# A change to a kernel

A Trainium2 kernel in raw Bass. Each change is traced through the code before it is run; then its result is given, and at the end why.

## The inputs

From the reference program:

~~~python
kernel_name = 'mk_gnn_preln_d4_gnn_r64_5a35c5'
~~~

The reference program's inputs, by name, type and shape:

~~~text
x: float32 [10000, 512]
src: int32 [5000]
dst: int32 [5000]
edge_attr_128: float32 [5000, 128]
edge_type_8: int32 [5000]
edge_weight: float32 [5000]
L0_gnn_W1: float32 [640, 1280]
L0_gnn_b1: float32 [1280]
L0_gnn_W2: float32 [1280, 1280]
L0_gnn_b2: float32 [1280]
L0_gnn_W3: float32 [1792, 640]
L0_gnn_b3: float32 [640]
L0_gnn_W4: float32 [640, 512]
L0_gnn_b4: float32 [512]
L1_gnn_W: float32 [512, 512]
L1_gnn_a_src: float32 [8, 64]
L1_gnn_a_dst: float32 [8, 64]
L1_gnn_et_emb: float32 [8, 8]
L1_gnn_ln_gamma: float32 [512]
L1_gnn_ln_beta: float32 [512]
L2_gnn_W: float32 [512, 512]
L2_gnn_b: float32 [512]
L3_gnn_W_gcn: float32 [512, 128]
L3_gnn_b_gcn: float32 [128]
L3_gnn_W_fc: float32 [512, 128]
L3_gnn_b_fc: float32 [512]
~~~

## The kernel

This version passes the check below. Parts that the changes do not touch are left out, as marked.

~~~python
import concourse.bass as bass
from concourse import mybir
from contextlib import ExitStack
F32 = mybir.dt.float32
F32R = mybir.dt.float32r
# ... lines 6 to 11 stand in the diff
NODES = 10000
EDGES = 5000
F = 512
FE = 128
IN = F + FE
HID = 2 * IN
KF = F // P
KI = IN // P
KH = HID // P
HEADS = 8
HD = F // HEADS
GW = F // 2
HALF = IN // 2
GROUP = 4
NEW = P - 1
ET = 40
EG = ET // GROUP
ER = EG // 2
NT = 80
NG = NT // GROUP
NR = NG // 2
ROWS_E = ET * P
# ... lines 34 to 38 left out
FAR = 1.0e6
# ... lines 40 to 46 left out
def over(ap, shape):
    return ap.broadcast_to(shape)
def layer_norm_stats(dve, rows, st, steps, base, var_ready):
    for i, row in enumerate(rows):
        dve.bn_stats(st["raw"][:, i, :], row).then_inc(steps, 1)
    dve.wait_ge(steps, base + len(rows))
    dve.sem_inc(st["go"], 1)
    for i in range(len(rows)):
        dve.bn_aggr(st["mv"][:, i, :], st["raw"][:, i, :]).then_inc(var_ready, 1)
def layer_norm_std(act, st, eps):
    return act.activation(st["std"][:, :], st["mv"][:, :, 1], ACT.Sqrt, bias=eps[:, 0:1])
def layer_norm_scale(dve, st, steps, base, norm_ready, times=None):
    dve.reciprocal(st["rstd"][:, :], st["std"][:, :]).then_inc(steps, 1)
# ... lines 60 to 65 left out
def relu_norm(act, out, x, st, i):
    return act.activation(out, x, ACT.Relu, bias=st["shift"][:, i:i + 1], scale=st["rstd"][:, i:i + 1])
class Core:
    def __init__(self, nc):
        self.nc = nc
        self.whole = ExitStack()
# ... lines 72 to 77 stand in the diff
    def sem(self, name):
# ... lines 79 to 84 stand in the diff
    def stats(self, stack, name):
        return {"go": self.sem(name + "_lngo"), "raw": self.sb(stack, name + "_raw", [P, 2 * GROUP, 6]),
                "mv": self.sb(stack, name + "_mv", [P, 2 * GROUP, 2]),
                "std": self.sb(stack, name + "_std", [P, 2 * GROUP]),
                "rstd": self.sb(stack, name + "_rstd", [P, 2 * GROUP]),
                "shift": self.sb(stack, name + "_shift", [P, 2 * GROUP])}
def split_on_act(act, raw, hi, loaded, count, hi_done):
    act.wait_ge(loaded, count)
    act.copy(hi, raw).then_inc(hi_done, 1)
def split_on_dve(dve, raw, hi, lo, hi_done, count, lo_done):
    dve.wait_ge(hi_done, count)
    dve.tensor_tensor(lo, raw, hi.bitcast(F32), ALU.subtract).then_inc(lo_done, 1)
def three(pe, out, a, b, first, last):
    (ah, al), (bh, bl) = a, b
    pe.matmul(out, ah, bh, start=first, stop=False)
    pe.matmul(out, ah, bl, start=False, stop=False)
# ... lines 101 to 108 stand in the diff
    onehot_ready, hist_read, hist_done = sem("a_onehot"), sem("a_hist_read"), sem("a_hist")
    count_ready, root_ready = sem("a_count"), sem("a_root")
# ... lines 111 to 119 stand in the diff
        wgt = sb("wgt", [P, ET])
        emb = sb("emb", [P, HEADS * HEADS])
# ... lines 122 to 145 stand in the diff
        b2c = sb("b2c", [P, KH])
        b2h, b2l = sb("b2h", [P, KH, P], F32R), sb("b2l", [P, KH, P], F32R)
        hist = core.ps(st, "a_hist_ps", [P, 2, 512])
        fold = core.ps(st, "a_fold_ps", [P, 4, 512])
        c2p = core.ps(st, "a_c2_ps", [P, 2, 512])
        by_block = lambda ap: ap.rearrange("p (k n) -> p k n", n=IN)
        X8 = l0["X"][:, :, :, :].rearrange("p b j f -> p (b j) f")
        W3raw = by_block(raw[:, :])
        W3h = by_block(l0["W1h"][:, :, :].rearrange("p k n -> p (k n)"))
        W3l = by_block(l0["W1l"][:, :, :].rearrange("p k n -> p (k n)"))
        W1raw = raw[:, :].rearrange("p (k n) -> p k n", n=HID)
        def blocks(engine, body):
            with engine.Fori(0, KH // 2 - 1) as it:
                for b in range(2):
                    body(it, b, True)
            body(KH // 2 - 1, 0, True)
            body(KH // 2 - 1, 1, False)
        assert 2 * (KH // 2 - 1) == 2 * GROUP
        with nc.Block() as block:
            @block.sync
            def _(sp):
# ... lines 167 to 213 stand in the diff
                    act.wait_ge(fold_ready, it * 2 + (b + 1))
                    for h in range(2):
                        act.copy(l0["W23h"][:, it * 2 + b, h * HALF:(h + 1) * HALF],
                                 fold[:, 2 * b + h, 0:HALF]).then_inc(fold_hi, 1)
                with act.Fori(0, KH // 2 - 1) as it:
                    for b in range(2):
                        body(it, b, True)
                act.wait_ge(var_ready, 2 * GROUP)
                layer_norm_std(act, stt, keep["eps"]).then_inc(std_ready, 1)
                body(KH // 2 - 1, 0, True)
# ... lines 224 to 236 stand in the diff
                pool.iota(slot_i[:, :], [[P, ET]], base=1, channel_multiplier=1).then_inc(iota_ready, 1)
                pool.iota(first_i[:, :], [[1, ET]], base=ROWS_E + 1, channel_multiplier=0).then_inc(iota_ready, 1)
                pool.memset(zeros[:, :], 0.0).then_inc(zero_ready, 1)
                pool.memset(ones[:, :], 1.0).then_inc(ones_ready, 1)
                pool.memset(keep["ident"][:, :], 1.0).then_inc(ident_ready, 1)
# ... lines 242 to 244 left out
                pool.memset(keep["rows"][:, ROWS_E:], 0).then_inc(zero_ready, 1)
                pool.wait_ge(idx_loaded, 16 * 7)
                pool.sem_inc(go, 1)
                for i, x in enumerate(tiles(l0["X"])):
                    pool.indirect_dma_start(x, None, a["x"][:, :], bass.IndirectOffsetOnAxis(keep["src"][:, i:i + 1], 0),
                                            bounds_check=NODES - 1, oob_is_err=False).then_inc(x_loaded, 16)
            @block.vector
            def _(dve):
                n = 0
                def step(ins):
                    nonlocal n
# ... lines 256 to 265 stand in the diff
                for k, ids in enumerate((src_i, dst_i)):
                    step(dve.tensor_scalar(hl[:, 2 * k, :], ids[:, :], 2, 127, ALU.logical_shift_right, ALU.bitwise_and))
                    step(dve.tensor_scalar(within[:, :], ids[:, :], GROUP - 1, None, ALU.bitwise_and))
# ... lines 269 to 322 stand in the diff
                        step(dve.memset(fac, 1.0))
                    for k in types:
                        step(dve.tensor_scalar(pick[:, :], typ_i[:, :], float(k), None, ALU.is_equal))
                        step(dve.tensor_tensor(term[:, :, :], over(pick[:, :].unsqueeze(2), [P, ET, HEADS]),
                                               over(emb[:, k * HEADS:(k + 1) * HEADS].unsqueeze(1), [P, ET, HEADS]), ALU.mult))
# ... lines 328 to 335 stand in the diff
                dve.wait_ge(ln_step, 2 * GROUP)
                for i in range(2 * GROUP):
# ... lines 338 to 396 stand in the diff
                        pe.wait_ge(w3_lo, k // 2 + 1)
                    for h in range(2):
                        w = slice(h * HALF, (h + 1) * HALF)
                        mm = three(pe, c2p[:, h, 0:HALF], (b2h[:, k, :], b2l[:, k, :]), (W3h[:, k, w], W3l[:, k, w]),
                                   k == 0, k == KH - 1)
                mm.then_inc(c2_ready, 1)
                pe.wait_ge(ends_ready, 1)
# ... lines 404 to 412 stand in the diff
def layer0_edges(nc, core, a, keep, l0, T0):
    sem = core.sem
    idx_staged, go = sem("b_idx"), sem("b_go")
    x_loaded = [sem("b_x0"), sem("b_x1")]
    attr_loaded = [sem("b_attr0"), sem("b_attr1")]
    dve_init = sem("b_init")
    ln_step, var_ready, std_ready, norm_ready, h_ready = (sem("b_" + n) for n in ("lnstep", "var", "std", "norm", "h"))
# ... lines 420 to 427 left out
    with ExitStack() as st:
        sb = lambda n, s, d=F32: core.sb(st, "b_" + n, s, d)
        X = l0["X"]
        attr = sb("attr", [P, 2, GROUP, FE])
        idx = sb("idx", [P, 2 * GROUP], I32)
        stt = core.stats(st, "b")
# ... lines 434 to 448 left out
        with nc.Block() as block:
            @block.gpsimd
            def _(pool):
                with pool.Fori(0, ER) as r:
                    pool.tensor_copy(idx[:, :], keep["src"][:, bass.ds(r * (2 * GROUP) + 2 * GROUP, 2 * GROUP)]).then_inc(idx_staged, 1)
                    pool.wait_ge(idx_staged, r + 1)
                    pool.wait_ge(tp_ready, r * (2 * KI) + 2 * KI)
                    pool.sem_inc(go, 1)
                    for i in range(2 * GROUP):
                        pool.indirect_dma_start(X[:, i // GROUP, i % GROUP, :], None, a["x"][:, :],
                                                bass.IndirectOffsetOnAxis(idx[:, i:i + 1], 0),
                                                bounds_check=NODES - 1, oob_is_err=False).then_inc(x_loaded[i // GROUP], 16)
# ... lines 461 to 479 left out
            def _(act):
                def root(r):
# ... lines 482 to 608 left out
            def _(pe):
                def transpose(r, b, chunks):
                    for c in chunks:
# ... lines 612 to 617 left out
                        for j in range(GROUP):
                            rows = X[:, b, j, c * P:(c + 1) * P] if c < KF else attr[:, b, j, :]
# ... lines 620 to 680 left out
def layer0_nodes(nc, core, a, keep, T0, x1):
    sem = core.sem
    w3_loaded, w_loaded, w_hi, w_lo, init = sem("c_w3"), sem("c_w"), sem("c_whi"), sem("c_wlo"), sem("c_init")
    x_loaded = [sem("c_x0"), sem("c_x1")]
# ... lines 685 to 687 left out
    ln_step, var_ready, std_ready, norm_ready, h_ready = (sem("c_" + n) for n in ("lnstep", "var", "std", "norm", "h"))
# ... lines 689 to 694 left out
    GT = 2 * GROUP
    with ExitStack() as st:
        sb = lambda n, s, d=F32: core.sb(st, "c_" + n, s, d)
        X = sb("X", [P, 2, GROUP, F])
        XB = sb("XB", [P, 2, GROUP, XV])
        G = sb("G", [P, 2, GROUP, IN])
        idx = sb("idx", [P, GT], I32)
        stt = core.stats(st, "c")
        one = core.stats(st, "c1")
        hTh, hTl = sb("hTh", [P, 2, KF, GROUP * P], F32R), sb("hTl", [P, 2, KF, GROUP * P], F32R)
        U = sb("U", [P, 2, GROUP, IN])
        R = sb("R", [P, 2, GROUP * P])
        zh, zl = sb("zh", [P, 2, KI, GROUP * P], F32R), sb("zl", [P, 2, KI, GROUP * P], F32R)
        W3h, W3l = sb("W3h", [P, KF, IN], F32R), sb("W3l", [P, KF, IN], F32R)
# ... lines 709 to 713 left out
        W3raw = U[:, 0, :, :]
# ... lines 715 to 781 left out
                    pool.tensor_copy(idx[:, :], keep["slot"][:, bass.ds(r * GT, GT)]).then_inc(idx_staged, 1)
# ... lines 783 to 1001 left out
def layer1_messages(nc, core, a, keep, x1, msg, logit, match):
    sem = core.sem
# ... lines 1004 to 1006 left out
    x_loaded = [[sem(f"d_x{b}{n}") for n in ("src", "dst")] for b in range(2)]
# ... lines 1008 to 1013 left out
    with ExitStack() as st:
        sb = lambda n, s, d=F32: core.sb(st, "d_" + n, s, d)
        X = sb("X", [P, 2, 2, GROUP, XV])
        idx = sb("idx", [P, 2, 2 * GROUP], I32)
# ... lines 1018 to 1142 left out
                    dve.tensor_tensor(match[:, w, :], keep["rows"][:, g * (GROUP * P):(g + 1) * (GROUP * P)].rearrange("p (j q) -> p j q", q=P),
                                      over(keep["dst"][:, w].unsqueeze(2), [P, GROUP, P]), ALU.is_equal).then_inc(built, 1)
# ... lines 1145 to 1218 left out
    return dve.tensor_tensor(heads[:, :, :], over(keep["heads"][:, :].unsqueeze(1), [P, ET, ET]),
                             over(keep["dst"][:, 0:ET].unsqueeze(2), [P, ET, ET]), ALU.is_equal)
def layer1_sums(nc, core, a, keep, msg, logit, match, T1):
    sem = core.sem
# ... lines 1223 to 1231 left out
    CH = EG * HEADS
    CW = GROUP * P
    with ExitStack() as st:
        sb = lambda n, s, d=F32: core.sb(st, "e_" + n, s, d)
# ... lines 1236 to 1239 left out
        rows = sb("rows", [1, 4 * CH])
        before, after = sb("before", [1, CH + 1]), sb("after", [1, CH + 1])
# ... lines 1242 to 1246 left out
        zeros = sb("zeros", [P, GW + HEADS])
        heads = sb("heads", [P, ET, ET], F32R)
# ... lines 1249 to 1338 left out
                def split(g, j):
                    dve.wait_ge(y_hi, g * GROUP + (j + 1))
                    dve.tensor_tensor(Yl[:, j, :], Y[:, j, 0, :], Yh[:, j, :].bitcast(F32), ALU.subtract).then_inc(y_lo, 1)
# ... lines 1342 to 1420 left out
def layer1_nodes(nc, core, a, keep, x1, T1, x2):
    sem = core.sem
    w_loaded = sem("n_w")
    RX, RG = 4, 3
    init = [sem(f"n_init{b}") for b in range(RG)]
    x_loaded = [sem(f"n_x{b}") for b in range(RX)]
# ... lines 1427 to 1432 left out
    with ExitStack() as st:
        sb = lambda n, s, d=F32: core.sb(st, "n_" + n, s, d)
        X = sb("X", [P, RX, GROUP, XV])
# ... lines 1436 to 1562 left out
                    dve.tensor_copy(O[:, g % 2, :, F:F + 2], over(keep["dis"][:, GROUP * g:GROUP * g + GROUP].unsqueeze(2), [P, GROUP, 2])
                                    ).then_inc(o_step, 1)
# ... lines 1565 to 1607 left out
def layer2_edges(nc, core, a, keep, x2, match, T2):
    sem = core.sem
    go = sem("f_go")
    x_loaded = [sem(f"f_x{j}") for j in range(GROUP)]
# ... lines 1612 to 1616 left out
    HW = W // 2
    with ExitStack() as st:
        sb = lambda n, s, d=F32: core.sb(st, "f_" + n, s, d)
        X = sb("X", [P, ET, XW])
        zeros = sb("zeros", [P, HW])
        heads = sb("heads", [P, ET, ET], F32R)
# ... lines 1623 to 1667 left out
                def split(t):
                    dve.wait_ge(y_hi, t + 1)
                    dve.tensor_tensor(Yl[:, t % GROUP, :], X[:, t, :], Yh[:, t % GROUP, :].bitcast(F32), ALU.subtract).then_inc(y_lo, 1)
# ... lines 1671 to 1716 left out
def layer2_nodes(nc, core, a, keep, x2, T2, x3, out):
    sem = core.sem
    w_loaded, w_hi, w_lo, init = sem("g_w"), sem("g_whi"), sem("g_wlo"), sem("g_init")
    idx_staged, go = sem("g_idx"), sem("g_go")
    RING = 4
    x_loaded = [sem(f"g_x{u}") for u in range(RING)]
# ... lines 1723 to 1730 left out
    with ExitStack() as st:
        sb = lambda n, s, d=F32: core.sb(st, "g_" + n, s, d)
        X = sb("X", [P, RING, GROUP, XW])
# ... lines 1734 to 1739 left out
        idx = sb("idx", [P, 2, GROUP], I32)
# ... lines 1741 to 1762 left out
                def body(it, u):
                    b = u % 2
                    sp.wait_ge(out_ready, it * 16 + (4 * u + 4 + GROUP))
                    sp.dma_start(group_rows(x3, it * RING + u, F), O[:, b, :, :]).then_inc(stored[b], 16)
                    sp.wait_ge(base_ready, it * RING + (u + 1 + 1))
                    if isinstance(it, int) and it * RING + u == NG - 1:
                        for p, n in LAST:
                            at = (NG - 1) * GROUP * P + p * GROUP
                            sp.dma_start(out[at:at + n * GROUP, :].rearrange("(p j) f -> p j f", p=n), B[p:p + n, b, :, :]
                                         ).then_inc(kept[b], 16)
                    else:
                        sp.dma_start(group_rows(out, it * RING + u, F), B[:, b, :, :]).then_inc(kept[b], 16)
                    if there(it, u, RING):
                        load(it + 1, u)
# ... lines 1777 to 1799 left out
                    pool.tensor_copy(idx[:, b, :], keep["slot2"][:, bass.ds(g * GROUP, GROUP)]).then_inc(idx_staged, 1)
# ... lines 1801 to 1806 left out
                def body(it, u):
                    if there(it, u, 3):
                        gather(*((it, 3) if u == 0 else (it + 1, u - 1)))
                    pool.wait_ge(out_ready, it * 16 + (4 * u + 4 + GROUP))
                    pool.wait_ge(kept[u % 2], it * 32 + 16 * (u // 2))
                    pool.sem_inc(go, 1)
                    pool.tensor_tensor(B[:, u % 2, :, :], O[:, u % 2, :, :], over(const[:, :].unsqueeze(1), [P, GROUP, F]),
                                       ALU.add).then_inc(base_ready, 1)
# ... lines 1815 to 1832 left out
                def body(it, u):
                    nxt = (it, u + 1) if u < 3 else (it + 1, 0)
                    two = (it, u + 2) if u < 2 else (it + 1, u - 2)
                    turn, norm = there(it, u, 1), there(it, u, 2)
                    if turn:
                        turned(*nxt, 0)
                    if turn:
                        turned(*nxt, 1)
                    if norm:
                        norm_rows(*two, (0, 1))
                        norm_rows(*two, (2,))
                    if turn:
                        turned(*nxt, 2)
                        turned(*nxt, 3)
                    if norm:
                        norm_rows(*two, (3,))
# ... lines 1849 to 1867 left out
                    dve.tensor_tensor(ns[:, u, :], ns[:, u, :], keep["dis2"][:, bass.ds(g * GROUP, GROUP)], ALU.add).then_inc(ns_step, 1)
# ... lines 1869 to 1951 left out
                def body(it, u):
                    nxt = (it, u + 1) if u < 3 else (it + 1, 0)
                    for j in range(GROUP):
                        product(it, u, j)
                        if there(it, u, 1):
                            for c in ((0,), (1,), (2, 3), ())[j]:
                                turn(*nxt, c)
# ... lines 1959 to 1968 left out
def layer3_edges(nc, core, a, keep, x3, match, out):
    sem = core.sem
    w_loaded, w_hi, w_lo, init = (sem("h_" + n) for n in ("w", "whi", "wlo", "init"))
    go, built = sem("h_go"), sem("h_built")
    x_loaded = [sem(f"h_x{j}") for j in range(GROUP)]
    ln_step, var_ready, std_ready, norm_ready, h_ready = (sem("h_" + n) for n in ("lnstep", "var", "std", "norm", "h"))
# ... lines 1975 to 1984 left out
    with ExitStack() as st:
        sb = lambda n, s, d=F32: core.sb(st, "h_" + n, s, d)
        X = sb("X", [P, ET, F])
        H = sb("H", [P, 2, GROUP, F])
        stt = core.stats(st, "h")
# ... lines 1990 to 1994 left out
        zeros = sb("zeros", [P, P])
        heads = sb("heads", [P, ET, ET], F32R)
# ... lines 1997 to 2014 left out
        with nc.Block() as block:
# ... lines 2016 to 2020 left out
            def _(pool):
                def rows(g):
                    for t in range(g * GROUP, g * GROUP + GROUP):
                        if t >= GROUP:
                            pool.wait_ge(x_loaded[t % GROUP], 16 * (t // GROUP))
                            pool.sem_inc(go, 1)
                        pool.indirect_dma_start(X[:, t, :], None, x3[:, :], bass.IndirectOffsetOnAxis(keep["src"][:, t:t + 1], 0),
                                                bounds_check=ROWS_N - 1, oob_is_err=False).then_inc(x_loaded[t % GROUP], 16)
# ... lines 2029 to 2065 left out
            def _(act):
                def root(g, b):
# ... lines 2068 to 2082 left out
                def body(g, b, turn, norm):
                    if turn:
                        for c in range(KF):
                            turned(g + 1, c)
                    act.wait_ge(sum_ready, g + 1)
                    act.wait_ge(z_ready, g * GROUP)
                    act.copy(Sh[:, :], sT[:, :]).then_inc(sum_hi, 1)
                    if norm:
                        root(g + 2, b)
                        norm_rows(g + 2, b, (0, 1))
                    if turn:
                        messages(g + 1)
                    if norm:
                        norm_rows(g + 2, b, (2, 3))
# ... lines 2097 to 2108 left out
            def _(dve):
# ... lines 2110 to 2138 left out
                def body(g, b, turn, norm):
                    for j in range(GROUP):
                        if norm:
                            dve.wait_ge(x_loaded[j], g * 16 + 48)
                            stats(g + 2, b, j)
                        if turn:
                            turned(g + 1, j)
                    if norm:
                        mean(g + 2, b)
                    dve.wait_ge(sum_hi, g + 1)
                    dve.tensor_tensor(Sl[:, :], sT[:, :], Sh[:, :].bitcast(F32), ALU.subtract).then_inc(sum_lo, 1)
                    if norm:
                        scale(g + 2, b)
                    finish(g, b, 0)
                    finish(g, b, 1)
                    if turn:
                        weigh(g + 1)
                    finish(g, b, 2)
                    finish(g, b, 3)
# ... lines 2158 to 2179 left out
            def _(pe):
# ... lines 2181 to 2202 left out
                def body(g, b, following, norm):
                    pe.wait_ge(y_out, g + 1)
                    pe.wait_ge(sum_lo, g)
                    for j in range(GROUP):
                        t = g * GROUP + j
                        own = match[:, bass.ds(t, 1), :].rearrange("p o q -> p (o q)").bitcast(F32)
                        head = heads[:, bass.ds(t, 1), :].rearrange("p o q -> p (o q)").bitcast(F32)
                        mm = pe.matmul(sT[:, j * P:(j + 1) * P], Y[:, j, :], own, start=True, stop=True)
                        if j == GROUP - 1:
                            mm.then_inc(sum_ready, 1)
                        mm = pe.matmul(cT[:, 0:ET], Y[:, j, :], head, start=False, stop=False)
                        if j == GROUP - 1:
                            mm.then_inc(y_read, 1)
                        if following:
                            turn(g + 1, 1 - b, j)
                    if following:
                        product(g + 1)
                    pe.wait_ge(sum_lo, g + 1)
                    out(g, 0)
                    out(g, 1)
                    if following:
                        turn_back(g + 1)
                    out(g, 2)
                    out(g, 3)
# ... lines 2227 to 2240 left out
                three(pe, z[0:ET, 0, :], (Ch[:, :], Cl[:, :]), (Wfh[:, :], Wfl[:, :]), True, True).then_inc(z_ready, 1)
def program(nc, a, out, stop_after=9):
    core = Core(nc)
    with core.whole:
        outer = core.whole
        keep = {
            "src": core.sb(outer, "src", [P, ET + 2 * GROUP], I32), "dst": core.sb(outer, "dstk", [P, ET + 2 * GROUP], I32),
            "rows": core.sb(outer, "rows", [P, ROWS_E + GROUP * P], U16), "fac": core.sb(outer, "fac", [P, ET, HEADS]),
            "wgt": core.sb(outer, "wgt", [P, ET]), "ident": core.sb(outer, "ident", [P, P]), "eps": core.sb(outer, "eps", [P, 1]),
            "slot": core.sb(outer, "slot", [P, NT + 8], I32), "slot2": core.sb(outer, "slot2", [P, NT + 8], I32),
            "heads": core.sb(outer, "heads", [P, ET], I32), "goes": core.sb(outer, "goes", [P, ET], I32),
# ... lines 2252 to 2255 left out
        def table(name, rows, width, last):
            return out if last == stop_after else nc.dram_tensor(name, (rows, width), F32).ap()
# ... lines 2258 to 2263 left out
        with ExitStack() as w:
            l0 = {"W1h": core.sb(w, "W1h", [P, KI, HID], F32R), "W1l": core.sb(w, "W1l", [P, KI, HID], F32R),
                  "W23h": core.sb(w, "W23h", [P, KH, IN], F32R), "W23l": core.sb(w, "W23l", [P, KH, IN], F32R),
                  "b1": core.sb(w, "b1", [P, KH]), "c2": core.sb(w, "c2", [P, IN]),
# ... lines 2268 to 2272 left out
        with ExitStack() as m:
# ... lines 2274 to 2280 left out
            if stop_after >= 4:
                core.run(layer1_nodes, a, keep, x1, T1, x2)
            if stop_after >= 5:
                core.run(layer2_edges, a, keep, x2, match, T2)
            if stop_after >= 6:
# ... lines 2286 to 2291 stand in the diff
                        np.full((tiles * P,) + v.shape[1:], back, v.dtype)])
    return np.ascontiguousarray(w[at + 1])
def lay_out(inputs, np):
    a = {}
    for n in ("x", "L1_gnn_et_emb", "L0_gnn_W1", "L0_gnn_b1", "L0_gnn_b2", "L0_gnn_W3", "L0_gnn_b3", "L0_gnn_W4", "L0_gnn_b4",
# ... lines 2297 to 2303 left out
    dst, src = np.asarray(inputs["dst"]), np.asarray(inputs["src"])
# ... lines 2305 to 2308 left out
    after = np.concatenate([nxt[1:, :ET], nxt[1:2, 1:]])
    after[0] = dw[0]
# ... lines 2311 to 2338 left out
~~~

## The check

Each version is built for the chip and then run in the instruction-level simulator with its race detector on. The run must end, and the outputs must be finite and agree with the reference within bounds. A version can fail by a data race, a semaphore race, a deadlock, NaN or inf, wrong values, a read of memory that it has not written, or a refusal by the build. The simulator fills memory that was never written with NaN and refuses most reads of bytes that still belong to an earlier tile. The race detector takes semaphore waits and drains, with what follows from them, as order. Queue order serves between TensorE's matmuls and transposes, except in the row-tile case below; on another engine it does not order a compute instruction's write after an earlier compute instruction's read, whatever the distance. It also counts as data races, when nothing orders them, two engines on one PSUM bank and 32-partition quadrant, reads included; two matmuls from different row tiles of one tiling mode into one bank and quadrant; and two Pool instructions in which different Q7 cores both read or both write the same 16 partitions, the cores being counted from each operand's start partition. A wait on an engine's compute instruction covers its earlier compute instructions. Most reads of SBUF or PSUM bytes last written under another tensor's name are refused, padding included.

## Change 1, to the kernel above

~~~diff
--- before.py
+++ after.py
@@ -6,6 +6,7 @@
 I32 = mybir.dt.int32
 U32 = mybir.dt.uint32
 U16 = mybir.dt.uint16
+BF16 = mybir.dt.bfloat16
 ALU = mybir.AluOpType
 ACT = mybir.ActivationFunctionType
 P = 128
@@ -72,6 +73,7 @@
         self.sems = []
     def run(self, build, *args):
         self.sems = []
+        self.cur=build.__name__
         build(self.nc, self, *args)
         self.nc.clear_and_free_semaphores(self.sems)
         self.nc.all_engine_barrier()
@@ -79,6 +81,16 @@
         self.sems.append(self.nc.alloc_semaphore(name))
         return self.sems[-1]
     def sb(self, stack, name, shape, dt=F32):
+        import numpy as np
+        n=1
+        for d in shape[1:]: n*=d
+        sz=n*(2 if dt in (U16,) else 4)
+        self.live=globals().setdefault("LIVE",{})
+        LIVE[name]=sz
+        stack.callback(lambda: LIVE.pop(name,None))
+        globals().setdefault("MAXU",{})
+        key=getattr(self,"cur","outer")
+        MAXU[key]=max(MAXU.get(key,0),sum(LIVE.values()))
         return stack.enter_context(self.nc.sbuf_tensor(name, shape, dt))
     def ps(self, stack, name, shape):
         return stack.enter_context(self.nc.psum_tensor(name, shape, F32))
@@ -101,8 +113,11 @@
     return pe.matmul(out, al, bh, start=False, stop=last)
 def prepare(nc, core, a, keep, l0):
     sem = core.sem
-    idx_loaded, small_loaded, w1_loaded, rows_loaded, packed = (sem("a_" + n) for n in ("idx", "small", "w1", "rows", "packed"))
+    idx_loaded, small_loaded, w1_loaded, packed = (sem("a_" + n) for n in ("idx", "small", "w1", "packed"))
+    rows_loaded = [sem("a_rows0"), sem("a_rows1")]
+    w3_free = sem("a_w3free")
     w3_loaded = [sem(f"a_w3p{q}") for q in range(5)]
+    b2_loaded = sem("a_b2")
     w2_loaded = [sem("a_w2l0"), sem("a_w2l1")]
     go, ends_ready, ends_done, ones_ready = sem("a_go"), sem("a_ends"), sem("a_endsdone"), sem("a_ones")
     iota_ready, zero_ready, ident_ready, dve_step = sem("a_iota"), sem("a_zero"), sem("a_ident"), sem("a_dve")
@@ -111,9 +126,9 @@
     w3_hi, w3_lo, w2_hi, w2_lo, w1_hi, w1_lo, b2_hi, b2_lo = (
         sem("a_" + n) for n in ("w3hi", "w3lo", "w2hi", "w2lo", "w1hi", "w1lo", "b2hi", "b2lo"))
     x_loaded, ln_step, var_ready, std_ready, norm_ready, x_normed = (sem("a_" + n) for n in ("x", "lnstep", "var", "std", "norm", "xnormed"))
-    fold_ready, fold_hi, fold_lo, c2_ready = sem("a_fold"), sem("a_fold_hi"), sem("a_fold_lo"), sem("a_c2")
+    fold_ready, fold_hi, fold_lo, c2_ready, c2_out = (sem("a_" + n) for n in ("fold", "fold_hi", "fold_lo", "c2", "c2out"))
     assert EG == KH
-    QR = ROWS_E // 4
+    QR = GROUP * P
     with ExitStack() as st:
         sb = lambda n, s, d=F32: core.sb(st, "a_" + n, s, d)
         dst_i, nxt_i, src_i, typ_i = (sb(n, [P, ET], I32) for n in ("dst", "nxt", "src", "typ"))
@@ -122,24 +137,25 @@
         hl = sb("hl", [P, 4, ET], I32)
         within = sb("within", [P, ET], I32)
         last = sb("last", [P, ET])
-        val = sb("val", [P, ET])
+        val = sb("val", [P, 4, ET], I32)
         iota_i = sb("iotai", [P, P], I32)
         iota_f = sb("iotaf", [P, P])
         slot_i = sb("sloti", [P, ET], I32)
         first_i = sb("firsti", [P, ET], I32)
         goes, head_ends, head_i, ends = sb("goes", [P, ET]), sb("headends", [P, ET]), sb("headi", [ET, 1], I32), sb("ends", [ET, 1])
-        at_head, move, val2 = sb("athead", [P, ET]), sb("move", [P, ET]), sb("val2", [P, ET])
-        rowed = sb("rowed", [P, GROUP, 2 * NT])
+        at_head, move = sb("athead", [P, ET]), sb("move", [P, ET])
+        rowed = sb("rowed", [P, GROUP, 4 * NT], BF16)
         pick = sb("pick", [P, ET])
         term = sb("term", [P, ET, HEADS])
-        onehot = sb("onehot", [P, 4, GROUP, P])
-        zeros = sb("zeros", [P, 2 * NT])
+        total = term[:, :, :].rearrange("p t h -> p (t h)")[:, 0:2 * NT]
+        onehot = sb("onehot", [P, 4, GROUP, P], BF16)
+        zeros = sb("zeros", [P, 4 * NT], BF16)
         ones = sb("ones", [P, 2])
         stt = core.stats(st, "ax")
         found = sb("found", [P, NT])
         far = sb("far", [P, NT])
         root = sb("root", [P, NT])
-        rows32 = onehot[:, :, :, :].rearrange("p a j q -> p (a j q)")[:, 0:QR].bitcast(I32)
+        rows32 = sb("rows32", [P, 2, QR], I32)
         raw = sb("raw", [P, KI * HID])
         W2m = sb("W2m", [P, 2, KH, P])
         W2h, W2l = sb("W2h", [P, 2, KH, P], F32R), sb("W2l", [P, 2, KH, P], F32R)
@@ -167,47 +183,56 @@
                 for q in range(5):
                     sp.dma_start(W3raw[:, 2 * q:2 * q + 2, :], a["L0_gnn_W3"][F + 2 * P * q:F + 2 * P * (q + 1), :]
                                  .rearrange("(k p) n -> p k n", p=P)).then_inc(w3_loaded[q], 16)
-                for q in range(4):
-                    if q:
-                        sp.wait_ge(packed, q)
-                    sp.dma_start(rows32, a["dst_row"][:, q * QR:(q + 1) * QR].broadcast_to([P, QR])).then_inc(rows_loaded, 16)
+                for k in range(2):
+                    sp.dma_start(W2m[:, k, :, :], a["W2T"][:, k * P:(k + 1) * P].rearrange("(k p) m -> p k m", p=P)
+                                 ).then_inc(w2_loaded[k], 16)
+                for tile, n in ((dst_i, "dst_win"), (nxt_i, "dst_next"), (src_i, "src_count"), (typ_i, "type_win"),
+                                (keep["src"], "src_win"), (keep["dst"], "dst_wide")):
+                    sp.dma_start(tile[:, :], a[n]).then_inc(idx_loaded, 16)
+                sp.dma_start(keep["heads"][:, :], a["dst_win"][0:1, :].broadcast_to([P, ET])).then_inc(idx_loaded, 16)
+                sp.dma_start(head_i[:, :], a["dst_win"][0:1, :].rearrange("o t -> t o"), allow_slow_non_contiguous=True).then_inc(small_loaded, 16)
+                sp.dma_start(wgt[:, :], a["weight_win"]).then_inc(small_loaded, 16)
+                sp.dma_start(emb[:, :], a["L1_gnn_et_emb"].rearrange("(o k) h -> o (k h)", o=1).broadcast_to([P, HEADS * HEADS])
+                             ).then_inc(small_loaded, 16)
+                def rows(q):
+                    if q >= 2:
+                        sp.wait_ge(packed, q - 1)
+                    sp.dma_start(rows32[:, q % 2, :], a["dst_row"][:, q * QR:(q + 1) * QR].broadcast_to([P, QR])).then_inc(rows_loaded[q % 2], 16)
+                sp.dma_start(l0["b1"][:, :], a["L0_gnn_b1"].rearrange("(k p) -> p k", p=P),
+                             allow_slow_non_contiguous=True).then_inc(small_loaded, 16)
                 for k in range(2, KH):
                     sp.wait_ge(w2_lo, k - 1)
                     sp.dma_start(W2m[:, k % 2, :, :], a["W2T"][:, k * P:(k + 1) * P].rearrange("(k p) m -> p k m", p=P)
                                  ).then_inc(w2_loaded[k % 2], 16)
+                    rows(k - 2)
                     if k == 3:
                         sp.wait_ge(w3_lo, 5)
                         sp.dma_start(W1raw, a["L0_gnn_W1"].rearrange("(k p) n -> p k n", p=P)).then_inc(w1_loaded, 16)
+                for q in range(KH - 2, KH):
+                    rows(q)
             @block.scalar
             def _(act):
-                act.dma_start(dst_i[:, :], a["dst_win"]).then_inc(idx_loaded, 16)
-                act.dma_start(nxt_i[:, :], a["dst_next"]).then_inc(idx_loaded, 16)
-                act.dma_start(src_i[:, :], a["src_count"]).then_inc(idx_loaded, 16)
-                act.dma_start(typ_i[:, :], a["type_win"]).then_inc(idx_loaded, 16)
-                act.dma_start(keep["src"][:, :], a["src_win"]).then_inc(idx_loaded, 16)
-                act.dma_start(keep["dst"][:, :], a["dst_wide"]).then_inc(idx_loaded, 16)
-                act.dma_start(keep["heads"][:, :], a["dst_win"][0:1, :].broadcast_to([P, ET])).then_inc(idx_loaded, 16)
-                act.dma_start(head_i[:, :], a["dst_win"][0:1, :].rearrange("o t -> t o"), allow_slow_non_contiguous=True).then_inc(small_loaded, 16)
-                act.dma_start(wgt[:, :], a["weight_win"]).then_inc(small_loaded, 16)
-                act.dma_start(emb[:, :], a["L1_gnn_et_emb"].rearrange("(o k) h -> o (k h)", o=1).broadcast_to([P, HEADS * HEADS])
-                              ).then_inc(small_loaded, 16)
                 act.dma_start(b2c[:, :], a["L0_gnn_b2"].rearrange("(k p) -> p k", p=P),
-                              allow_slow_non_contiguous=True).then_inc(small_loaded, 16)
-                act.dma_start(l0["b1"][:, :], a["L0_gnn_b1"].rearrange("(k p) -> p k", p=P),
-                              allow_slow_non_contiguous=True).then_inc(small_loaded, 16)
-                for k in range(2):
-                    act.dma_start(W2m[:, k, :, :], a["W2T"][:, k * P:(k + 1) * P].rearrange("(k p) m -> p k m", p=P)
-                                  ).then_inc(w2_loaded[k], 16)
-                act.wait_ge(small_loaded, 80)
+                              allow_slow_non_contiguous=True).then_inc(b2_loaded, 16)
+                act.wait_ge(b2_loaded, 16)
                 act.copy(b2h[:, :, :], over(b2c[:, :].unsqueeze(2), [P, KH, P])).then_inc(b2_hi, 1)
                 def split(it, b):
                     act.wait_ge(w2_loaded[b], it * 16 + 16)
                     act.copy(W2h[:, b, :, :], W2m[:, b, :, :]).then_inc(w2_hi, 1)
-                split(0, 0)
+                def split1(chunks):
+                    for k in chunks:
+                        act.wait_ge(w3_free, k + 1)
+                        act.copy(l0["W1h"][:, k, :], W1raw[:, k, :]).then_inc(w1_hi, 1)
                 for q in range(5):
                     act.wait_ge(w3_loaded[q], 16)
                     act.copy(W3h[:, 2 * q:2 * q + 2, :], W3raw[:, 2 * q:2 * q + 2, :]).then_inc(w3_hi, 1)
-                def body(it, b, more):
+                split(0, 0)
+                def body(it, b, more, tail=False):
+                    if tail:
+                        split1(range(KI - 2))
+                        act.wait_ge(count_ready, 1)
+                        act.activation(root[:, :], found[:, :], ACT.Sqrt).then_inc(root_ready, 1)
+                        split1((KI - 2,))
                     if more:
                         act.wait_ge(fold_ready, it * 2 + b)
                         split(*((it, 1) if b == 0 else (it + 1, 0)))
@@ -224,13 +249,12 @@
                 act.wait_ge(norm_ready, 1)
                 for i, x in enumerate(tiles(l0["X"])):
                     relu_norm(act, x, x, stt, i).then_inc(x_normed, 1)
-                body(KH // 2 - 1, 1, False)
-                act.wait_ge(count_ready, 1)
-                act.activation(root[:, :], found[:, :], ACT.Sqrt).then_inc(root_ready, 1)
                 act.wait_ge(w1_loaded, 16)
-                act.wait_ge(hist_done, 1)
-                for k in range(KI):
-                    act.copy(l0["W1h"][:, k, :], W1raw[:, k, :]).then_inc(w1_hi, 1)
+                body(KH // 2 - 1, 1, False, tail=True)
+                split1((KI - 1,))
+                act.wait_ge(c2_ready, 1)
+                for h in range(2):
+                    act.copy(l0["c2"][:, h * HALF:(h + 1) * HALF], c2p[:, h, 0:HALF]).then_inc(c2_out, 1)
             @block.gpsimd
             def _(pool):
                 pool.iota(iota_i[:, :], [[1, P]], base=0, channel_multiplier=0).then_inc(iota_ready, 1)
@@ -256,10 +280,21 @@
                     n += 1
                     ins.then_inc(dve_step, 1)
                     dve.wait_ge(dve_step, n)
-                def spread(q):
-                    dve.wait_ge(rows_loaded, 16 * (q + 1))
-                    dve.tensor_copy(keep["rows"][:, q * QR:(q + 1) * QR], rows32).then_inc(packed, 1)
+                def spread(it, b):
+                    dve.wait_ge(rows_loaded[b], it * 16 + 16)
+                    dve.tensor_copy(keep["rows"][:, bass.ds((it * 2 + b) * QR, QR)], rows32[:, b, :]).then_inc(packed, 1)
                 step(dve.memset(keep["eps"][:, :], EPS))
+                def split(it, b):
+                    dve.wait_ge(w2_hi, it * 2 + (b + 1))
+                    dve.tensor_tensor(W2l[:, b, :, :], W2m[:, b, :, :], W2h[:, b, :, :].bitcast(F32), ALU.subtract).then_inc(w2_lo, 1)
+                dve.wait_ge(b2_hi, 1)
+                dve.tensor_tensor(b2l[:, :, :], over(b2c[:, :].unsqueeze(2), [P, KH, P]), b2h[:, :, :].bitcast(F32),
+                                  ALU.subtract).then_inc(b2_lo, 1)
+                for q in range(5):
+                    dve.wait_ge(w3_hi, q + 1)
+                    dve.tensor_tensor(W3l[:, 2 * q:2 * q + 2, :], W3raw[:, 2 * q:2 * q + 2, :],
+                                      W3h[:, 2 * q:2 * q + 2, :].bitcast(F32), ALU.subtract).then_inc(w3_lo, 1)
+                split(0, 0)
                 dve.wait_ge(iota_ready, 3)
                 dve.wait_ge(idx_loaded, 16 * 7)
                 step(dve.tensor_copy(iota_f[:, :], iota_i[:, :]))
@@ -269,54 +304,68 @@
                     step(dve.tensor_scalar(hl[:, 2 * k + 1, :], ids[:, :], 9, 2, ALU.logical_shift_right, ALU.logical_shift_left))
                     step(dve.tensor_tensor(hl[:, 2 * k + 1, :], hl[:, 2 * k + 1, :], within[:, :], ALU.add))
                 step(dve.tensor_tensor(last[:, :], dst_i[:, :], nxt_i[:, :], ALU.not_equal))
-                step(dve.tensor_tensor(val[:, :], last[:, :], slot_i[:, :], ALU.mult))
+                step(dve.tensor_tensor(val[:, 0, :], last[:, :], slot_i[:, :], ALU.mult))
                 step(dve.tensor_tensor(at_head[:, :], dst_i[:, :], keep["heads"][:, :], ALU.is_equal))
                 step(dve.tensor_tensor(move[:, :], first_i[:, :], slot_i[:, :], ALU.subtract))
                 step(dve.tensor_tensor(move[:, :], move[:, :], at_head[:, :], ALU.mult))
                 step(dve.tensor_tensor(move[:, :], move[:, :], slot_i[:, :], ALU.add))
-                step(dve.tensor_tensor(val2[:, :], last[:, :], move[:, :], ALU.mult))
+                step(dve.tensor_tensor(val[:, 1, :], last[:, :], move[:, :], ALU.mult))
+                step(dve.tensor_scalar(val[:, 2:4, :], val[:, 0:2, :], P - 1, None, ALU.bitwise_and))
+                step(dve.tensor_scalar(val[:, 0:2, :], val[:, 0:2, :], 7, None, ALU.logical_shift_right))
                 dve.tensor_tensor(head_ends[:, :], last[:, :], at_head[:, :], ALU.mult).then_inc(ends_ready, 1)
                 dve.wait_ge(ends_ready, 1)
                 step(dve.tensor_tensor(goes[:, :], last[:, :], head_ends[:, :], ALU.subtract))
                 step(dve.tensor_scalar(goes[:, :], goes[:, :], -FAR, FAR, ALU.mult, ALU.add))
                 step(dve.tensor_tensor(keep["goes"][:, :], dst_i[:, :], goes[:, :], ALU.add))
-                spread(0)
-                dve.wait_ge(b2_hi, 1)
-                dve.tensor_tensor(b2l[:, :, :], over(b2c[:, :].unsqueeze(2), [P, KH, P]), b2h[:, :, :].bitcast(F32),
-                                  ALU.subtract).then_inc(b2_lo, 1)
-                spread(1)
-                def split(it, b):
-                    dve.wait_ge(w2_hi, it * 2 + (b + 1))
-                    dve.tensor_tensor(W2l[:, b, :, :], W2m[:, b, :, :], W2h[:, b, :, :].bitcast(F32), ALU.subtract).then_inc(w2_lo, 1)
-                split(0, 0)
-                for q in range(5):
-                    dve.wait_ge(w3_hi, q + 1)
-                    dve.tensor_tensor(W3l[:, 2 * q:2 * q + 2, :], W3raw[:, 2 * q:2 * q + 2, :],
-                                      W3h[:, 2 * q:2 * q + 2, :].bitcast(F32), ALU.subtract).then_inc(w3_lo, 1)
-                    if q in (1, 3):
-                        spread(q // 2 + 2)
-                def body(it, b, more, stat=False):
+                def body(it, b, more, stat=False, tail=False):
                     g = it * 2 + b
                     if more:
                         split(*((it, 1) if b == 0 else (it + 1, 0)))
-                    if stat:
-                        dve.bn_stats(stt["raw"][:, bass.ds(g, 1), :].rearrange("p o c -> p (o c)"),
-                                     X8[:, bass.ds(g, 1), :].rearrange("p o f -> p (o f)")).then_inc(ln_step, 1)
                     dve.wait_ge(hist_read, g)
                     for q, (part, width) in enumerate(((0, P), (1, NT), (2, P), (3, NT))):
                         cols = over(hl[:, part, bass.ds(g * GROUP, GROUP)].unsqueeze(2), [P, GROUP, width])
                         dve.tensor_tensor(onehot[:, q, :, 0:width], over(iota_f[:, 0:width].unsqueeze(1), [P, GROUP, width]),
                                           cols, ALU.is_equal).then_inc(onehot_ready, 1)
-                    dve.wait_ge(onehot_ready, g * 6 + 4)
-                    for k, v in enumerate((val, val2)):
+                    dve.wait_ge(onehot_ready, g * 8 + 4)
+                    for k in range(4):
                         dve.tensor_tensor(rowed[:, :, k * NT:(k + 1) * NT], onehot[:, 3, :, 0:NT],
-                                          over(v[:, bass.ds(g * GROUP, GROUP)].unsqueeze(2), [P, GROUP, NT]),
+                                          over(val[:, k, bass.ds(g * GROUP, GROUP)].unsqueeze(2), [P, GROUP, NT]),
                                           ALU.mult).then_inc(onehot_ready, 1)
+                    if tail:
+                        dve.wait_ge(hist_done, 1)
+                        dve.tensor_scalar(found[:, :], hist[:, 0, 0:NT], 1.0, None, ALU.add).then_inc(count_ready, 1)
+                        split1(range(KI - 2))
+                        dve.wait_ge(root_ready, 1)
+                        step(dve.reciprocal(keep["dis"][:, 0:NT], root[:, :]))
+                        slots()
+                        split1((KI - 2,))
                     for h in range(2):
                         dve.wait_ge(fold_hi, it * 4 + (2 * b + h + 1))
                         dve.tensor_tensor(l0["W23l"][:, it * 2 + b, h * HALF:(h + 1) * HALF], fold[:, 2 * b + h, 0:HALF],
                                           l0["W23h"][:, it * 2 + b, h * HALF:(h + 1) * HALF].bitcast(F32),
                                           ALU.subtract).then_inc(fold_lo, 1)
+                    if stat:
+                        dve.wait_ge(x_loaded, 16 * 2 * GROUP)
+                        dve.bn_stats(stt["raw"][:, bass.ds(g, 1), :].rearrange("p o c -> p (o c)"),
+                                     X8[:, bass.ds(g, 1), :].rearrange("p o f -> p (o f)")).then_inc(ln_step, 1)
+                    if tail:
+                        split1((KI - 1,))
+                    else:
+                        spread(it, b)
+                def split1(chunks):
+                    for k in chunks:
+                        dve.wait_ge(w1_hi, k + 1)
+                        dve.tensor_tensor(l0["W1l"][:, k, :], W1raw[:, k, :], l0["W1h"][:, k, :].bitcast(F32),
+                                          ALU.subtract).then_inc(w1_lo, 1)
+                def slots():
+                    step(dve.tensor_scalar(total, hist[:, 1, 0:2 * NT], float(P), None, ALU.mult))
+                    step(dve.tensor_tensor(total, total, hist[:, 1, 2 * NT:4 * NT], ALU.add))
+                    step(dve.tensor_scalar(keep["has"][:, 0:NT], total[:, 0:NT], 0.0, None, ALU.is_gt))
+                    step(dve.tensor_scalar(far[:, :], keep["has"][:, 0:NT], -FAR, FAR - 1.0, ALU.mult, ALU.add))
+                    step(dve.tensor_tensor(keep["dis2"][:, :], keep["dis"][:, :], keep["dis"][:, :], ALU.mult))
+                    step(dve.tensor_tensor(keep["dish"][:, :], keep["dis"][:, :], keep["has"][:, :], ALU.mult))
+                    step(dve.tensor_tensor(keep["slot"][:, 0:NT], total[:, 0:NT], far[:, :], ALU.add))
+                    step(dve.tensor_tensor(keep["slot2"][:, 0:NT], total[:, NT:2 * NT], far[:, :], ALU.add))
                 fac = keep["fac"][:, :, :]
                 def factors(types):
                     if 0 in types:
@@ -328,8 +377,6 @@
                         step(dve.tensor_tensor(fac, fac, term[:, :, :], ALU.add))
                     if HEADS - 1 in types:
                         step(dve.tensor_tensor(fac, fac, over(wgt[:, :].unsqueeze(2), [P, ET, HEADS]), ALU.mult))
-                dve.wait_ge(x_loaded, 16 * 2 * GROUP)
-                dve.wait_ge(packed, 4)
                 with dve.Fori(0, KH // 2 - 1) as it:
                     for b in range(2):
                         body(it, b, True, True)
@@ -338,59 +385,61 @@
                     dve.bn_aggr(stt["mv"][:, i, :], stt["raw"][:, i, :]).then_inc(var_ready, 1)
                 dve.wait_ge(std_ready, 1)
                 layer_norm_scale(dve, stt, ln_step, 2 * GROUP + 1, norm_ready)
+                dve.wait_ge(small_loaded, 64)
                 factors(range(HEADS // 2))
                 body(KH // 2 - 1, 0, True)
                 factors(range(HEADS // 2, HEADS))
-                body(KH // 2 - 1, 1, False)
                 step(dve.tensor_copy(keep["wgt"][:, :], wgt[:, :]))
                 step(dve.memset(keep["wgt"][0:1, :], 0.0))
-                dve.wait_ge(hist_done, 1)
-                dve.tensor_scalar(found[:, :], hist[:, 0, 0:NT], 1.0, None, ALU.add).then_inc(count_ready, 1)
-                dve.wait_ge(root_ready, 1)
-                step(dve.reciprocal(keep["dis"][:, 0:NT], root[:, :]))
-                step(dve.tensor_scalar(keep["has"][:, 0:NT], hist[:, 1, 0:NT], 0.0, None, ALU.is_gt))
-                step(dve.tensor_scalar(far[:, :], keep["has"][:, 0:NT], -FAR, FAR - 1.0, ALU.mult, ALU.add))
                 step(dve.memset(keep["slot"][:, :], 1 << 20))
                 step(dve.memset(keep["slot2"][:, :], 1 << 20))
                 step(dve.memset(keep["dis"][:, NT:NT + 8], 0.0))
                 step(dve.memset(keep["has"][:, NT:NT + 8], 0.0))
-                step(dve.tensor_tensor(keep["dis2"][:, :], keep["dis"][:, :], keep["dis"][:, :], ALU.mult))
-                step(dve.tensor_tensor(keep["dish"][:, :], keep["dis"][:, :], keep["has"][:, :], ALU.mult))
-                step(dve.tensor_tensor(keep["slot"][:, 0:NT], hist[:, 1, 0:NT], far[:, :], ALU.add))
-                step(dve.tensor_tensor(keep["slot2"][:, 0:NT], hist[:, 1, NT:2 * NT], far[:, :], ALU.add))
-                for k in range(KI):
-                    dve.wait_ge(w1_hi, k + 1)
-                    dve.tensor_tensor(l0["W1l"][:, k, :], W1raw[:, k, :], l0["W1h"][:, k, :].bitcast(F32),
-                                      ALU.subtract).then_inc(w1_lo, 1)
+                spread(KH // 2 - 1, 1)
+                body(KH // 2 - 1, 1, False, tail=True)
                 dve.wait_ge(ends_done, 1)
+                dve.wait_ge(c2_out, 2)
                 step(dve.tensor_scalar(ends[:, :], c2p[0:ET, 1, 400:401], -FAR, FAR, ALU.mult, ALU.add))
                 step(dve.tensor_tensor(keep["head_goes"][:, :], head_i[:, :], ends[:, :], ALU.add))
-                dve.wait_ge(c2_ready, 1)
-                for h in range(2):
-                    step(dve.tensor_copy(l0["c2"][:, h * HALF:(h + 1) * HALF], c2p[:, h, 0:HALF]))
             @block.tensor
             def _(pe):
+                def fold_part(b, chunks):
+                    for k in chunks:
+                        for h in range(2):
+                            w = slice(h * HALF, (h + 1) * HALF)
+                            mm = three(pe, fold[:, 2 * b + h, 0:HALF], (W2h[:, b, k, :], W2l[:, b, k, :]),
+                                       (W3h[:, k, w], W3l[:, k, w]), k == 0, k == KH - 1)
+                    return mm
+                def places(g):
+                    pe.wait_ge(onehot_ready, g * 8 + 8)
+                    for j in range(GROUP):
+                        pe.matmul(hist[:, 0, 0:NT], onehot[:, 0, j, :], onehot[:, 1, j, 0:NT], start=False, stop=False)
+                        mm = pe.matmul(hist[:, 1, 0:4 * NT], onehot[:, 2, j, :], rowed[:, j, :], start=False, stop=False)
+                    mm.then_inc(hist_read, 1)
                 def body(it, b, more):
                     g = it * 2 + b
                     pe.wait_ge(w2_lo, g + 1)
                     pe.wait_ge(fold_lo, it * 4 + (2 * b + 2))
-                    for h in range(2):
-                        w = slice(h * HALF, (h + 1) * HALF)
-                        for k in range(KH):
-                            if h == 0 and k % 2 == 0:
-                                pe.wait_ge(w3_lo, k // 2 + 1)
-                            mm = three(pe, fold[:, 2 * b + h, 0:HALF], (W2h[:, b, k, :], W2l[:, b, k, :]),
-                                       (W3h[:, k, w], W3l[:, k, w]), k == 0, k == KH - 1)
-                    mm.then_inc(fold_ready, 1)
-                    pe.wait_ge(onehot_ready, g * 6 + 6)
-                    for j in range(GROUP):
-                        pe.matmul(hist[:, 0, 0:NT], onehot[:, 0, j, :], onehot[:, 1, j, 0:NT], start=False, stop=False)
-                        mm = pe.matmul(hist[:, 1, 0:2 * NT], onehot[:, 2, j, :], rowed[:, j, :], start=False, stop=False)
-                    mm.then_inc(hist_read, 1)
+                    if more:
+                        fold_part(b, range(KH)).then_inc(fold_ready, 1)
+                        places(g)
+                        return
+                    for k in range(0, KH, 2):
+                        mm = fold_part(b, (k, k + 1))
+                        if k == KH - 2:
+                            mm.then_inc(fold_ready, 1)
+                            pe.sem_inc(w3_free, 1)
+                        else:
+                            mm.then_inc(w3_free, 1)
+                        if k == 2:
+                            places(g)
+                            pe.matmul(hist[:, 0, 0:NT], zeros[:, 0:P], zeros[:, 0:NT], start=False, stop=True)
+                            mm = pe.matmul(hist[:, 1, 0:4 * NT], zeros[:, 0:P], zeros[:, 0:4 * NT], start=False, stop=True)
+                            mm.then_inc(hist_done, 1)
                 pe.sem_inc(fold_lo, 4)
                 pe.wait_ge(zero_ready, 1)
                 pe.matmul(hist[:, 0, 0:NT], zeros[:, 0:P], zeros[:, 0:NT], start=True, stop=False)
-                pe.matmul(hist[:, 1, 0:2 * NT], zeros[:, 0:P], zeros[:, 0:2 * NT], start=True, stop=False)
+                pe.matmul(hist[:, 1, 0:4 * NT], zeros[:, 0:P], zeros[:, 0:4 * NT], start=True, stop=False)
                 pe.wait_ge(b2_lo, 1)
                 for k in range(KH):
                     if k % 2 == 0:
@@ -404,9 +453,6 @@
                 pe.wait_ge(ones_ready, 1)
                 pe.matmul(c2p[0:ET, 1, 400:402], head_ends[:, :], ones[:, :], start=True, stop=True).then_inc(ends_done, 1)
                 blocks(pe, body)
-                pe.matmul(hist[:, 0, 0:NT], zeros[:, 0:P], zeros[:, 0:NT], start=False, stop=True)
-                mm = pe.matmul(hist[:, 1, 0:2 * NT], zeros[:, 0:P], zeros[:, 0:2 * NT], start=False, stop=True)
-                mm.then_inc(hist_done, 1)
 def turn_plan(r, t):
     during = ((0, 1), (2, 3), (4,), ())[t % GROUP]
     return (r, 1, during) if t < GROUP else (r + 1, 0, during)
@@ -2286,6 +2332,8 @@
                 core.run(layer2_nodes, a, keep, x2, T2, x3, out)
             if stop_after >= 7:
                 core.run(layer3_edges, a, keep, x3, match, out)
+import collections
+USE=collections.OrderedDict()
 def windows(v, np, tiles, front, back):
     at = NEW * np.arange(tiles)[None, :] - 1 + np.arange(P)[:, None]
     w = np.concatenate([np.full((1,) + v.shape[1:], front, v.dtype), v,
~~~

### Trace

1. Hunks in order.
- `BF16` is defined. `run` sets `self.cur`. `sb` gains Python bookkeeping in `LIVE` and `MAXU`.
- Semaphores: `rows_loaded` becomes a pair; `w3_free`, `b2_loaded` and `c2_out` are new. `QR` goes from 1280 to 512.
- Buffers: `val` is [P,4,ET] I32, `val2` goes, `onehot`, `rowed` and `zeros` become BF16, `total` aliases `term`, and `rows32` gets its own memory.
- SP takes over the index loads and the small loads except `b2c`.
- ACT: `b2_loaded` wait, a `tail` with `split1`, and the copy of `c2p` to `c2`.
- DVE: W3 and W2 splits come first; `spread` goes into each body but the last; the tail holds counts, `split1` and `slots`.
- PE: `fold_part`, `places`, `w3_free`, and the histogram closed inside the last body.
- `USE` is added at the end.

2. Bookkeeping. `globals().setdefault("LIVE",{})` runs before `LIVE[name]=sz`, and `MAXU` is made likewise. The builders passed to `run` are plain functions with `__name__`. No instruction is emitted.

3. Space. `onehot` falls from 8192 to 4096 bytes, and `rows32` adds 2*512*4 = 4096. `rowed` stays 2560 (4*160*4 = 4*320*2) and `zeros` stays 640. `val` plus `val2` go from 320 to 640. Net growth is 320 bytes per partition. Some allocations are left out, so the total cannot be formed; growth is small.

4. Row pieces. There are ROWS_E/QR = 5120/512 = 10. SP calls `rows(k - 2)` for k=2..9 (q 0..7), then 8 and 9. `rows(q)` waits `packed` q-1, so `spread` of piece q-2 has finished with slot q%2. DVE waits `rows_loaded[b]` at 16 for it=0, 48 for it=2 and 80 for it=4. Do two loads share a semaphore in flight? Load q+2 is issued only after `packed` q+1, which covers `spread(q)`, which waited for load q in full. Closed.

5. Does SP's order deadlock with DVE? At k=9 SP waits `w2_lo` 8, made by split 7 in body 6, and `packed` 6, made by body 5. Body 7 needs piece 7, issued at that k. Pieces 8 and 9 wait only `packed` 7 and 8, which bodies 6 and 7 give. The W2 load at k waits `w2_lo` k-1, so split k-2 has left its slot. No cycle.

6. Small loads. `small_loaded` receives `head_i`, `wgt`, `emb` and `b1`: 4*16 = 64, the new wait before `factors`. `idx_loaded` still gets 7*16 = 112. `b2c` has its own semaphore; DVE reads it after `b2_hi`, which ACT gives after `b2_loaded`. All waits are for full counts.

7. W1 over W3 in `raw`. SP waits `w3_lo` 5 before the W1 load, so DVE has read all five pieces, and each followed `w3_hi` from ACT. ACT waits `w1_loaded` 16 before `split1`; DVE reads W1raw after `w1_hi`. Closed.

8. Values. `val[:,0]` and `val[:,1]` are integers up to about 5160. Columns 2:4 take `& 127` before 0:2 are shifted right by 7, each under `step`. High parts are at most 40 and low parts at most 127, exact in BF16. `rowed` holds hi, hi2, lo, lo2; `slots` forms 128*hist[0:160] + hist[160:320], so `total` is slot then slot2. Both matmul operands are BF16 and accumulate in fp32; 4*NT = 320 columns fit a bank. The opening start=True matmuls cover the same columns, so the written-bits are right.

9. One-hot handshake. Each body adds 4+4 to `onehot_ready`; DVE waits 8g+4 before multiplying, PE waits 8g+8, and DVE waits `hist_read` g before overwriting. g=0: 4, 8, 0; g=5: 44, 48, 5; g=9: 76, 80, 9. This agrees.

10. Fold order. k is now outer and h inner, so two accumulation groups are open, but in banks 2b and 2b+1, each with its own start at k=0. Does losing the `w3_lo` waits matter? The c2 loop earlier on PE waits `w3_lo` up to 5. Closed.

11. Tail for deadlock. PE body 9 needs `w2_lo` 10 (split in body 8) and `fold_lo` 4*4+4 = 20, that is 4 plus 16 from bodies 0..7. At k=2 PE waits `onehot_ready` 80, which DVE gives before `dve.wait_ge(hist_done, 1)`. PE then closes the histogram. DVE gives `count_ready`; ACT does chunks 0..2, waits `count_ready`, gives `root_ready`, then chunk 3. DVE waits `w1_hi` 1..3, `root_ready`, `w1_hi` 4, then `fold_hi`. ACT waits `fold_ready` 10 with PE already free. No cycle.

12. Overwriting W3h by W1h. HID = 2*IN, so chunk k of W1h is W3 blocks 2k and 2k+1. For k=0,2,4,6 the increment sits on the last matmul reading them, and the c2 matmuls are earlier on PE. The last is different: `mm.then_inc(fold_ready, 1)` then `pe.sem_inc(w3_free, 1)`. Is chunk 4 freed early? ACT reaches `split1((KI - 1,))` only after `fold_ready` 10, given by that matmul itself. Memory closed.

13. Can that standalone increment satisfy `w3_free` 4 in place of the k=6 matmul's? The Trainium skill on PSUM says an increment on a trailing nop is no completion signal. If `sem_inc` is such a sequencer instruction, 12 matmuls after k=6 lie within the 64-deep TensorE queue, so the count could reach 4 early on silicon. The check, however, takes queue order between TensorE's matmuls and transposes as order, and a wait on an engine's compute instruction covers its earlier compute instructions. If `sem_inc` counts as one of these, its increment follows the four matmul increments. The builder's form of `sem_inc` is not printed, so this stays a risk and not a proven fault.

14. PSUM sharing. ACT reads `c2p` after `fold_ready` 10, later than PE's `ends` matmul in the same bank; PE matmuls complete in order, per the Trainium skill. DVE waits `c2_out` 2 before reading `c2p`, so the two readers do not meet. DVE reads `hist` after `hist_done`; PE then writes only `fold` banks.

15. DVE reuse. `total` overwrites `term` after `factors`, all under `step`. `keep["slot"]` is filled by `memset`, and `dis` and `has` get their last 8 columns by `memset`, before `slots()`; the reciprocal before it writes `dis` 0:NT and `slots()` itself first writes `has` 0:NT, so `dis2` and `dish` read no unwritten bytes. `bn_stats` waits `x_loaded` 128 in each body. W1l chunk k follows `w1_hi`, hence `w3_free`, so PE has finished with W3l.

16. Weighing. Counts, values, aliases and waits close. The riskiest access is ACT's write of W1h over W3h; `act.wait_ge(w3_free, k + 1)` and, for the last chunk, `fold_ready` 10 close it. The one open point is the standalone increment of `w3_free`, a possible semaphore race. The forecast is a pass, with C as the main alternative.

Verdict before the run: it passes the check (chance of passing: 62 in 100).

### Result

The version failed with a semaphore race.

~~~text
SemaphoreRace: PE (I-1065) increments semaphore 106:a_w3free from 4 to 5 and is not ordered after Activation (I-201)'s wait for it >= 1, which can be met by PE (I-1005) (incremented it to 1) and also by this update: on hardware the wait may pass after either.
~~~

## Trying a fix

Step 13 raised this risk. I-1065 is the `pe.sem_inc(w3_free, 1)`, taking 106:a_w3free from 4 to 5; I-1005 is the first chunk's matmul; I-201 is `split1`'s first wait. The repair can drop that unordered increment; `fold_ready` 10 already guards the last chunk.

~~~diff
--- before.py
+++ after.py
@@ -222,5 +222,6 @@
                 def split1(chunks):
                     for k in chunks:
-                        act.wait_ge(w3_free, k + 1)
+                        if k < KI - 1:
+                            act.wait_ge(w3_free, k + 1)
                         act.copy(l0["W1h"][:, k, :], W1raw[:, k, :]).then_inc(w1_hi, 1)
                 for q in range(5):
@@ -429,5 +430,4 @@
                         if k == KH - 2:
                             mm.then_inc(fold_ready, 1)
-                            pe.sem_inc(w3_free, 1)
                         else:
                             mm.then_inc(w3_free, 1)
~~~

`w3_free` now rises only on the matmuls at k=0, 2, 4 and 6, so it ends at 4, the highest count ACT waits for. Chunk 4 runs after `fold_ready` 10, attached to the last matmul reading W3; DVE follows through `w1_hi`. No wait lacks an increment and no space is added. The remaining risk is a second fault in this large change that the first one hid. Chance of passing: 82 in 100.

The patched version passed the check.

The run confirms that the program passes without the fifth increment, with `fold_ready` 10 alone guarding chunk 4; the patched version was not run on a chip. This cures the fault: the detached increment is gone, and the four left all sit on matmuls. No ordering is added, and no overlap or part of the change is given up. The printed code shows no second place to mend.

## Why change 1 failed

The rule that decides is on the Trainium skill's PSUM page: a sequencer instruction waits only for earlier ones to be dispatched. So the fifth increment is ordered neither after I-201's wait nor after I-1005's increment, which that wait counts. Before the change, `act.wait_ge(hist_done, 1)` stood before all W1 splits, on PE's final matmul. On a chip (not run), an early count of 4 could let ACT write W1h chunk 3 over W3h blocks 6 and 7 while PE may still read them.

The trace in hindsight. Step 13 went wrong. It found the right instruction and the right hazard, then set it aside: "If `sem_inc` counts as one of these, its increment follows the four matmul increments." That would extend the checker's TensorE queue order to a sequencer instruction. It also called the point open because "The builder's form of `sem_inc` is not printed". Yet the change itself wrote `mm.then_inc(fold_ready, 1)` on one line and a detached `pe.sem_inc(w3_free, 1)` on the next, so the difference was in plain view.

Of the `sem_inc`, step 12 asked only whether chunk 4 was freed early, so its "Memory closed." did not hold for chunks 0 to 3. `fold_ready` does protect chunk 4, but the surplus unit endangers the waits for 1 to 4, and step 13 tested 4 alone. Step 15's "hence `w3_free`, so PE has finished with W3l" rests on the same unsafe count, and so does step 16's claim that `act.wait_ge(w3_free, k + 1)` closes the write of W1h.

To carry over. When a change mixes a standalone `sem_inc` with increments of the same semaphore attached to engine instructions, check whether the detached unit can satisfy any smaller wait early. It is safe where it is ordered after that wait, or after the increments that the wait counts. Protecting the final consumer by another semaphore does not protect those smaller waits.
